# A change to a kernel

A Trainium2 kernel in raw Bass. Each change is traced through the code before it is run; then its result is given, and at the end why.

## The inputs

From the reference program:

~~~python
kernel_name = 'mk_gnn_preln_d2_gnn_r8_14eea4'
~~~

The reference program's inputs, by name, type and shape:

~~~text
x: float32 [12500, 32]
src: int32 [400000]
dst: int32 [400000]
edge_attr_32: float32 [400000, 32]
edge_attr_4: float32 [400000, 4]
edge_weight: float32 [400000]
L1_gnn_W1: float32 [32, 64]
L1_gnn_b1: float32 [64]
L1_gnn_W2: float32 [64, 256]
L1_gnn_b2: float32 [256]
L1_gnn_si_w0: float32 [8, 8]
L1_gnn_si_w1: float32 [8, 8]
~~~

## The kernel

This version passes the check below. Parts that the changes do not touch are left out, as marked.

~~~python
from contextlib import ExitStack
import concourse.bass as bass
from concourse import mybir
P = 128
G = 5
SUP = G * P
HALF = SUP // 2
WIN = 64
RING = 4
MUL = 8
D = 4 * MUL
HID = 64
BLK = MUL * MUL
WN = 4 * BLK
HV = (MUL // 2) * 3 * MUL
PEG = 3
GB = 8
JG = 4
EPS = 1e-5
F32 = mybir.dt.float32
BF16 = mybir.dt.bfloat16
I32 = mybir.dt.int32
ALU = mybir.AluOpType
ACT = mybir.ActivationFunctionType
AX = mybir.AxisListType.X
def largest_divisor(n, most):
    return max(k for k in range(1, most + 1) if n % k == 0)
def gnn_two_layers(nc, x, src_t, src_flat, dst_flat, dst_t, ew_t, sh_t, ft, w1_2, b1_2, w2_aug, si_mat, iota,
                   lane, blocks, ident, sel, out):
    N = x.shape[0]
    S = src_t.shape[0]
    T = S * G
    NP = largest_divisor(N, 125)
    J = N // NP
    GR = J // JG
    GU = largest_divisor(GR, 5)
    SPP = largest_divisor(S, 125)
    SK = S // SPP
    FULL = S // RING
    NWIN = -(-N // WIN)
    AW = NWIN * WIN + WIN
    NC = -(-N // (GB * P))
    KD = NC * GB * D
    assert NC * D <= 512
    assert J % JG == 0 and FULL >= 2 and GU >= 2
    def uses(r):
        return FULL + (1 if r < S % RING else 0)
    def pool_tiles(r):
        return G - 1 if r < PEG else G
    def before(b, r, k):
        return b + (r - k) // RING, (r - k) % RING
    with ExitStack() as ctx:
        def sb(name, shape, dt=F32):
            return ctx.enter_context(nc.sbuf_tensor(name, shape, dt))
        def psum(name, shape):
            return ctx.enter_context(nc.psum_tensor(name, shape, F32))
        def sem(name):
            return ctx.enter_context(nc.semaphore(name))
        def sems(name):
            return [sem(f"{name}{r}") for r in range(RING)]
        h0_dram = nc.dram_tensor("h0_table", [N, D], F32).ap()
        h1_dram = nc.dram_tensor("h1_table", [N, D], F32).ap()
        base_dram = nc.dram_tensor("base_table", [S], I32).ap()
        span_dram = nc.dram_tensor("span_table", [S], I32).ap()
# ... lines 65 to 72 left out
        fold_ps = w_ps[:].rearrange("p q k n -> p (q k) n")
        acc = sb("acc", [D, AW])
        x_sb = sb("x_sb", [NP, J * D])
        big = sb("big", [P, max(J * D, SK * SUP, KD)])
        st_sum, st_neg, st_var = (sb(n, [NP, J]) for n in ("st_sum", "st_neg", "st_var"))
        st_eps, st_std, st_inv = (sb(n, [NP, J]) for n in ("st_eps", "st_std", "st_inv"))
        stage_flat = sb("stage", [P, max(GU * NP, J * D, 3 * KD // 2)])
        stage = stage_flat[:, 0:GU * NP].rearrange("p (k n) -> p k n", k=GU)
        feat = sb("feat", [P, max(GU, PEG), JG * D])
        rel_sb = sb("rel_sb", [P, T])
        base_row, span_row = sb("base_row", [1, S], I32), sb("span_row", [1, S], I32)
        span_max = sb("span_max", [1, 1], I32)
        base_bc = sb("base_bc", [P, S], I32)
        least, most = sb("least", [SPP, SK]), sb("most", [SPP, SK])
        least_i, span_i = sb("least_i", [SPP, SK], I32), sb("span_i", [SPP, SK], I32)
# ... lines 88 to 96 left out
        si_raw, si_sb = sb("si_raw", [JG * D, JG * D]), sb("si_sb", [JG * D, JG * D])
# ... lines 98 to 112 left out
        table = big[:, 0:KD]
# ... lines 114 to 119 left out
        x_in, dst_in, dstt_in, const_in = (
            sem(n) for n in ("x_in", "dst_in", "dstt_in", "const_in"))
        reduced, table_ready, tab_out, tab_in, rel_ready = (
            sem(n) for n in ("reduced", "table_ready", "tab_out", "tab_in", "rel_ready"))
        cleared, ones_set, pads_set = sem("cleared"), sem("ones_set"), sem("pads_set")
        norm_step, var_ready, std_ready, h_ready, h_out = (
            sem(n) for n in ("norm_step", "var_ready", "std_ready", "h_ready", "h_out"))
        act_staged, dve_staged, folded, added = ([sem(f"{n}{layer}") for layer in (0, 1)] for n in (
            "act_staged", "dve_staged", "folded", "added"))
        res_out = sem("res_out")
        si_scaled, feat_staged, turned, turned_copied, si_done, si_added = (
            sem(n) for n in ("si_scaled", "feat_staged", "turned", "turned_copied", "si_done", "si_added"))
        idx0_in, z0_in, ew_in = sems("idx0_in"), sems("z0_in"), sems("ew_in")
        msg0_ready, sum0_ready, acc0_done = sem("msg0_ready"), sem("sum0_ready"), sem("acc0_done")
        keys_in = [sem(f"keys_in{r}") for r in range(PEG)]
        table_padded, table_in, split_act, split_dve = (
            sem(n) for n in ("table_padded", "table_in", "split_act", "split_dve"))
# ... lines 137 to 141 left out
        prod_step, msg1_ready, sum1_ready, sum1_copied, total1_ready, acc1_done = (
            sem(n) for n in ("prod_step", "msg1_ready", "sum1_ready", "sum1_copied", "total1_ready", "acc1_done"))
        def supertiles(eng, body, lag=0):
            for s in range(RING):
                body(0, s, s)
            with eng.Fori(1, FULL) as b:
                for r in range(RING):
                    body(b, r, None)
            for s in range(FULL * RING, S + lag):
                body(s // RING, s % RING, s)
        def groups(eng, body):
            for k in range(GU):
                body(k, k, True)
            if GR > GU:
                with eng.Fori(1, GR // GU) as g:
                    for k in range(GU):
                        body(g * GU + k, k, False)
        span_ready = sem("span_ready")
        wide_free, wide_in, wide_z = ([sem(f"{n}{layer}") for layer in (0, 1)] for n in ("wide_free", "wide_in", "wide_z"))
        wide_step, wide_hot, wide_sum = ([sem(f"{n}{layer}") for layer in (0, 1)] for n in ("wide_step", "wide_hot", "wide_sum"))
        wide_added = [sem("wide_added0"), sem("wide_added1")]
        wide_partial, wide_copied = sem("wide_partial"), sem("wide_copied")
        def if_wide(eng):
            eng.wait_ge(span_ready, 1)
            return eng.If(eng.value_load(span_max[0:1, 0:1], min_val=0, max_val=N - 1) >= WIN)
        block = ctx.enter_context(nc.Block())
        @block.sync
        def _(sp):
            sp.dma_start(big[0:SPP, 0:SK * SUP].bitcast(I32),
                         dst_flat.rearrange("(p e) -> p e", p=SPP)).then_inc(dst_in, 16)
            sp.dma_start(x_sb[:], x.rearrange("(p j) d -> p (j d)", p=NP)).then_inc(x_in, 16)
            sp.dma_start(rel_sb[:].bitcast(I32), dst_t).then_inc(dstt_in, 16)
            for to, of in ((iota_sb, iota), (lane_sb, lane), (block_sb, blocks), (id_sb, ident), (sel_sb, sel), (w1_sb, w1_2), (b1_sb, b1_2),
                           (w2_sb, w2_aug), (si_raw, si_mat)):
                sp.dma_start(to[:], of).then_inc(const_in, 16)
            sp.wait_ge(table_ready, 2)
            sp.dma_start(base_dram.rearrange("(p k) -> p k", p=SPP), least_i[:]).then_inc(tab_out, 16)
            sp.dma_start(span_dram.rearrange("(p k) -> p k", p=SPP), span_i[:]).then_inc(tab_out, 16)
            sp.wait_ge(tab_out, 32)
            sp.dma_start(base_row[:], base_dram.rearrange("(a s) -> a s", a=1)).then_inc(tab_in, 16)
            sp.dma_start(span_row[:], span_dram.rearrange("(a s) -> a s", a=1)).then_inc(tab_in, 16)
            sp.dma_start(base_bc[:], base_dram.rearrange("(a s) -> a s", a=1).to_broadcast([P, S])
                         ).then_inc(tab_in, 16)
            sp.wait_ge(h_ready, 1)
            sp.dma_start(h0_dram.rearrange("(p j) d -> p (j d)", p=NP), big[0:NP, 0:J * D]).then_inc(h_out, 16)
            whole = N // P * P
            sp.wait_ge(h_out, 16)
            sp.wait_ge(table_padded, 1)
            sp.dma_start(table[:, 0:whole // P * D].rearrange("a (k d) -> a k d", d=D),
                         h0_dram[0:whole].rearrange("(k a) d -> a k d", a=P)).then_inc(table_in, 16)
            if whole < N:
                sp.dma_start(table[0:N - whole, whole // P * D:(whole // P + 1) * D], h0_dram[whole:N]
                             ).then_inc(table_in, 16)
            def load0(b, r, s):
                n = b * RING + r
                if s is None or s >= RING:
                    sp.wait_ge(z0_in[r], b * 16 * pool_tiles(r))
                    sp.nop(nofuse=True)
                    sp.wait_ge(msg0_ready, n - RING + 1)
                    sp.nop(nofuse=True)
                sp.dma_start(idx[:, r, :], src_t[n]).then_inc(idx0_in[r], 16)
                sp.dma_start(ew_sb[:, r, :], ew_t[n]).then_inc(ew_in[r], 16)
                if r < PEG:
                    sp.dma_start(key_in[:, r, :], src_flat[n, :, (G - 1) * P:G * P].to_broadcast([P, P])
                                 ).then_inc(keys_in[r], 16)
            supertiles(sp, load0)
            def wide_loads(layer, loads):
                with if_wide(sp):
                    with sp.Fori(0, S) as n:
                        sp.wait_ge(wide_free[layer], n + 1)
                        for to, of in loads:
                            sp.dma_start(to, of[n]).then_inc(wide_in[layer], 16)
                    sp.wait_ge(wide_free[layer], S + 1)
            wide_loads(0, [(idx[:, 0, :], src_t), (ew_sb[:, 0, :], ew_t)])
            sp.wait_ge(h_ready, 2)
            sp.dma_start(h1_dram.rearrange("(p j) d -> p (j d)", p=NP), big[0:NP, 0:J * D]).then_inc(h_out, 16)
            def load1(b, r, s):
                n = b * RING + r
                if s is not None and s < RING:
                    sp.wait_ge(z0_in[r], uses(r) * 16 * pool_tiles(r))
                else:
                    sp.wait_ge(z1_in[r], b * 16 * G)
                sp.dma_start(idx[:, r, :], src_t[n]).then_inc(idx1_in[r], 16)
                if s is None or s >= RING:
                    sp.wait_ge(hidpre_ready, n - RING + 1)
                sp.dma_start(ft_sb[0:2 * D, r, :], ft[n]).then_inc(ft_in[r], 16)
                if s is None or s >= RING:
                    sp.wait_ge(msg1_ready, n - RING + 1)
                sp.dma_start(sh_sb[:, r].rearrange("p g c -> p (g c)"), sh_t[n]).then_inc(sh_in[r], 16)
# ... lines 231 to 236 left out
        def _(pool):
            pool.memset(acc[:], 0.0).then_inc(cleared, 1)
            pool.wait_ge(cleared, 1)
            pool.memset(ft_sb[2 * D:], 0.0).then_inc(cleared, 1)
            pool.wait_ge(cleared, 2)
            pool.memset(hid[HID:], 0.0).then_inc(cleared, 1)
            pool.wait_ge(cleared, 3)
            pool.memset(hid[HID:HID + 1], 1.0).then_inc(ones_set, 1)
            def gathers(rows, idx_in, z_in, used, tiles):
                def gather(b, r, s):
                    n = b * RING + r
                    pool.wait_ge(idx_in[r], (b + 1) * 16)
                    if s is None or s >= RING:
                        pool.nop(nofuse=True)
                        pool.wait_ge(used, n - RING + 1)
                    pool.nop(nofuse=True)
                    for u in range(tiles(r)):
                        pool.indirect_dma_start(
                            z[:, r, u, :], None, rows,
                            bass.IndirectOffsetOnAxis(ap=idx[:, r, u:u + 1], axis=0)).then_inc(z_in[r], 16)
                return gather
            pool.wait_ge(ones_set, 1)
            pool.nop(nofuse=True)
            pool.wait_ge(h_out, 16)
            pool.nop(nofuse=True)
            supertiles(pool, gathers(h0_dram, idx0_in, z0_in, sum0_ready, pool_tiles))
            def wide_gathers(layer, rows, loads):
                with if_wide(pool):
                    with pool.Fori(0, S) as n:
                        pool.wait_ge(wide_in[layer], (n + 1) * 16 * loads)
                        pool.nop(nofuse=True)
                        for u in range(G):
                            pool.indirect_dma_start(
                                z[:, 0, u, :], None, rows,
                                bass.IndirectOffsetOnAxis(ap=idx[:, 0, u:u + 1], axis=0)).then_inc(wide_z[layer], 16)
            wide_gathers(0, h0_dram, 2)
            pool.wait_ge(folded[0], GR)
            pool.memset(prod2[:, :, :, HV + 3 * MUL:P], 0.0).then_inc(pads_set, 1)
            pool.wait_ge(pads_set, 1)
            pool.memset(acc[:], 0.0).then_inc(cleared, 1)
            pool.wait_ge(h_out, 32)
            pool.nop(nofuse=True)
            supertiles(pool, gathers(h1_dram, idx1_in, z1_in, msg1_ready, lambda r: G))
            wide_gathers(1, h1_dram, 3)
        assert JG * D == P and G == 5 and 4 * WN == 1024
        def stage_columns(op, n, k, js, staged):
            for j in js:
                col = acc[:, 0:N].rearrange("r (p j) -> r j p", p=NP)[:, bass.ds(n * JG + j, 1), :]
                last = op(stage[j * D:(j + 1) * D, k:k + 1], col)
            last.then_inc(staged, 1)
        @block.scalar
        def _(act):
            act.wait_ge(var_ready, 1)
            nc.scalar.activation(st_std[:], st_eps[:], ACT.Sqrt).then_inc(std_ready, 1)
            act.wait_ge(const_in, 16 * 9)
            nc.scalar.activation(si_sb[:], si_raw[:], ACT.Copy, scale=MUL ** -0.5).then_inc(si_scaled, 1)
            act.wait_ge(table_in, 16 * (1 + (N % P > 0)))
            flat = parts.rearrange("p t c b d -> p t (c b d)")
            nc.scalar.activation(flat[:, 0], table, ACT.Copy).then_inc(split_act, 1)
            act.wait_ge(split_dve, 1)
            nc.scalar.activation(flat[:, 1], table, ACT.Copy).then_inc(split_act, 1)
            act.wait_ge(acc0_done, S)
            with if_wide(act):
                act.wait_ge(wide_free[0], S + 1)
            def act_stages(staged, folded):
                def stage_half(n, k, first):
                    if not first:
                        act.wait_ge(folded, n - GU + 1)
                        act.nop(nofuse=True)
                    stage_columns(lambda to, of: nc.scalar.activation(to, of, ACT.Copy), n, k, (0, 1), staged)
                groups(act, stage_half)
            act_stages(act_staged[0], folded[0])
            act.wait_ge(var_ready, 2)
            nc.scalar.activation(st_std[:], st_eps[:], ACT.Sqrt).then_inc(std_ready, 1)
            act.wait_ge(h_ready, 2)
            def stage_feat(n, k, first):
                if not first:
                    act.wait_ge(turned, n - GU + 1)
                    act.nop(nofuse=True)
                nc.scalar.activation(feat[0:NP, k], big[0:NP, bass.ds(n * JG * D, JG * D)], ACT.Copy
                                     ).then_inc(feat_staged, 1)
            def copy_turned(n, k, first):
                act.wait_ge(turned, n + 1)
                if not first:
                    act.nop(nofuse=True)
                    act.wait_ge(si_done, n - GU + 1)
                nc.scalar.activation(stage[:, k], fold_ps[:, k, 0:NP], ACT.Copy
                                     ).then_inc(turned_copied, 1)
            def si_copies(n, k, first):
                stage_feat(n, k, first)
                copy_turned(n, k, first)
            groups(act, si_copies)
            def relu_halves(q):
                nc.scalar.activation(hid[0:HID, q, 0:HALF], hp_ps[0:HID, 0:HALF], ACT.Relu, bias=b1_sb[0:HID])
                nc.scalar.activation(hid[0:HID, q, HALF:SUP], hp_ps[HID:P, 0:HALF], ACT.Relu,
                                     bias=b1_sb[HID:P]).then_inc(hid_ready, 1)
# ... lines 333 to 361 left out
        def _(pe):
# ... lines 363 to 383 left out
            def wide_sums(layer, before, sums):
                with if_wide(pe):
                    with pe.Fori(0, S) as n:
                        before(n)
                        with pe.Fori(0, NWIN) as w:
                            pe.wait_ge(wide_hot[layer], n * NWIN + w + 1)
                            pe.nop(nofuse=True)
                            sums(n * NWIN + w).then_inc(wide_sum[layer], 1)
            def wide_sums0(turn):
                for u in range(G):
                    mm = pe.matmul(total0_ps, z[:, 0, u, :], onehot[:, 0, u, :],
                                   start=(u == 0), stop=(u == G - 1))
                return mm
            wide_sums(0, lambda n: None, wide_sums0)
            pe.wait_ge(const_in, 16 * 9)
            def folds(layer):
                def fold(n, k, first):
                    pe.wait_ge(act_staged[layer], n + 1)
                    pe.wait_ge(dve_staged[layer], n + 1)
                    if not first:
                        pe.wait_ge(added[layer], n - GU + 1)
                    pe.matmul(fold_ps[0:NP, k, 0:P], stage[:, k], id_sb[:], start=True, stop=True
                              ).then_inc(folded[layer], 1)
                groups(pe, fold)
            folds(0)
            pe.wait_ge(si_scaled, 1)
            pe.wait_ge(ones_set, 1)
            def self_interaction(n, k, first):
                pe.wait_ge(feat_staged, n + 1)
                if first:
                    pe.wait_ge(added[0], GR)
                else:
                    pe.wait_ge(si_added, n - GU + 1)
                pe.transpose(fold_ps[:, k, 0:NP], feat[0:NP, k], id_sb[0:NP, 0:NP]).then_inc(turned, 1)
                pe.wait_ge(turned_copied, n + 1)
                pe.matmul(fold_ps[0:NP, k, P:2 * P], stage[:, k], si_sb[:],
                          start=True, stop=True).then_inc(si_done, 1)
            groups(pe, self_interaction)
            def hidden(r):
                return pe.matmul(hp_ps[:, 0:HALF], w1_sb[:], ft_sb[:, r, :], start=True, stop=True)
            def weights(q, meanwhile=lambda: None):
                for u in (4, 0, 1, 2, 3):
                    if u == 3:
                        meanwhile()
                    mm = pe.matmul(wts_ps[q][:, u, :], hid[:, q, u * P:(u + 1) * P], w2_sb[:],
                                   start=True, stop=True)
                return mm
# ... lines 431 to 470 left out
            def wide_weights(n):
# ... lines 472 to 476 left out
                weights(0).then_inc(wts_ready, 1)
            def wide_sums1(turn):
                window_sums(0).then_inc(wide_partial, 1)
                pe.wait_ge(wide_copied, turn + 1)
                pe.nop(nofuse=True)
                return product_sums(1)
            wide_sums(1, wide_weights, wide_sums1)
            folds(1)
        @block.vector
        def _(dve):
            dve.wait_ge(dst_in, 16)
            dst_s = big[0:SPP, 0:SK * SUP].bitcast(I32).rearrange("p (k e) -> p k e", k=SK)
            nc.vector.tensor_reduce(least[:], dst_s, AX, ALU.min).then_inc(reduced, 1)
            nc.vector.tensor_reduce(most[:], dst_s, AX, ALU.max).then_inc(reduced, 1)
            dve.wait_ge(reduced, 2)
            nc.vector.tensor_copy(least_i[:], least[:]).then_inc(table_ready, 1)
            nc.vector.tensor_tensor(span_i[:], most[:], least[:], ALU.subtract).then_inc(table_ready, 1)
            nodes = [NP, J, D]
            def view(t):
                return t[0:NP, 0:J * D].rearrange("p (j d) -> p j d", d=D)
            def norm(turn):
                step = 4 * turn
                nc.vector.tensor_reduce(st_sum[:], view(x_sb), AX, ALU.add).then_inc(norm_step, 1)
                dve.wait_ge(norm_step, step + 1)
                nc.vector.tensor_scalar(st_neg[:], st_sum[:], -1.0 / D, None, ALU.mult).then_inc(norm_step, 1)
                dve.wait_ge(norm_step, step + 2)
                nc.vector.tensor_tensor(view(big), view(x_sb), st_neg[:].unsqueeze(2).to_broadcast(nodes),
                                        ALU.add).then_inc(norm_step, 1)
                dve.wait_ge(norm_step, step + 3)
                nc.vector.tensor_tensor(view(stage_flat), view(big), view(big), ALU.mult).then_inc(norm_step, 1)
                dve.wait_ge(norm_step, step + 4)
                nc.vector.tensor_reduce(st_var[:], view(stage_flat), AX, ALU.add).then_inc(reduced, 1)
                dve.wait_ge(reduced, 3 + turn * 2)
                nc.vector.tensor_scalar(st_eps[:], st_var[:], 1.0 / D, EPS, ALU.mult, ALU.add).then_inc(var_ready, 1)
                dve.wait_ge(std_ready, 1 + turn)
                nc.vector.reciprocal(st_inv[:], st_std[:]).then_inc(reduced, 1)
                dve.wait_ge(reduced, 4 + turn * 2)
                nc.vector.scalar_tensor_tensor(view(big), view(big), 0.0,
                                               st_inv[:].unsqueeze(2).to_broadcast(nodes),
                                               ALU.max, ALU.mult).then_inc(h_ready, 1)
            dve.wait_ge(x_in, 16)
            norm(0)
            dve.wait_ge(dstt_in, 16)
            dve.wait_ge(tab_in, 48)
            nc.vector.tensor_tensor(rel_sb[:].rearrange("p (s g) -> p s g", g=G),
                                    rel_sb[:].bitcast(I32).rearrange("p (s g) -> p s g", g=G),
                                    base_bc[:].unsqueeze(2).to_broadcast([P, S, G]),
                                    ALU.subtract).then_inc(rel_ready, 1)
            nc.vector.tensor_reduce(span_max[:], span_row[:], AX, ALU.max).then_inc(span_ready, 1)
            dve.wait_ge(rel_ready, 1)
            dve.wait_ge(const_in, 16 * 9)
            dve.wait_ge(h_out, 16)
            nc.vector.memset(table[:, N // P * D:KD], 0.0).then_inc(table_padded, 1)
            flat = parts.rearrange("p t c b d -> p t (c b d)")
            dve.wait_ge(split_act, 1)
            nc.vector.tensor_tensor(table, table, flat[:, 0], ALU.subtract).then_inc(split_dve, 1)
            dve.wait_ge(split_act, 2)
            nc.vector.tensor_tensor(flat[:, 2], table, flat[:, 1], ALU.subtract).then_inc(split_dve, 1)
            def tile_columns(t, n):
                return t[:, bass.ds(n * G, G)]
            def one_hots(n, r):
                return nc.vector.tensor_tensor(
                    onehot[:, r], iota_sb[:].unsqueeze(1).to_broadcast([P, G, WIN]),
                    tile_columns(rel_sb, n).unsqueeze(2).to_broadcast([P, G, WIN]), ALU.is_equal)
            def take_sums(n, s, ready, done, total_ps):
                base = dve.value_load(base_row[0:1, bass.ds(n, 1)], min_val=0, max_val=N - 1)
                dve.wait_ge(ready, n + 1)
# ... lines 544 to 595 left out
            def wide_supertiles(layer, before, last_add, total_ps):
                free, stepped, hot, summed = wide_free[layer], wide_step[layer], wide_hot[layer], wide_sum[layer]
                added = wide_added[layer]
                with if_wide(dve):
                    dve.wait_ge(last_add, S)
                    dve.nop(nofuse=True)
                    dve.engine_nop().then_inc(free, 1)
                    with dve.Fori(0, S) as n:
                        dve.wait_ge(wide_z[layer], (n + 1) * 16 * G)
                        dve.nop(nofuse=True)
                        before(n)
                        rel = tile_columns(rel_sb, n)
                        nc.vector.tensor_scalar(wide_near[:], rel, float(WIN), float(2 * AW), ALU.is_lt, ALU.mult
                                                ).then_inc(stepped, 1)
                        nc.vector.tensor_tensor(wide_dst[:], rel, base_bc[:, bass.ds(n, 1)].to_broadcast([P, G]),
                                                ALU.add).then_inc(stepped, 1)
                        dve.wait_ge(stepped, n * 3 + 2)
                        nc.vector.tensor_tensor(wide_dst[:], wide_dst[:], wide_near[:], ALU.add).then_inc(stepped, 1)
                        dve.wait_ge(stepped, n * 3 + 3)
                        dve.nop(nofuse=True)
                        with dve.Fori(0, NWIN) as w:
                            turn = n * NWIN + w
                            nc.vector.tensor_tensor(
                                onehot[:, 0], iota_sb[:].unsqueeze(1).to_broadcast([P, G, WIN]),
                                wide_dst[:].unsqueeze(2).to_broadcast([P, G, WIN]), ALU.is_equal).then_inc(hot, 1)
                            dve.wait_ge(summed, turn + 1)
                            dve.nop(nofuse=True)
                            nc.vector.tensor_scalar(wide_dst[:], wide_dst[:], float(-WIN), None, ALU.add
                                                    ).then_inc(added, 1)
                            at = acc[:, bass.ds(w * WIN, WIN)]
                            nc.vector.tensor_tensor(at, at, total_ps, ALU.add).then_inc(added, 1)
                            dve.wait_ge(added, turn * 2 + 2)
                            dve.nop(nofuse=True)
                        dve.engine_nop().then_inc(free, 1)
# ... lines 630 to 633 left out
            wide_supertiles(0, wide_messages0, acc0_done, total0_ps)
            def group_columns(n):
                return x_sb[:, bass.ds(n * JG * D, JG * D)]
            def dve_folds(layer):
                def stage_half(n, k, first):
                    if not first:
                        dve.wait_ge(folded[layer], n - GU + 1)
                        dve.nop(nofuse=True)
                    stage_columns(nc.vector.tensor_copy, n, k, (2, 3), dve_staged[layer])
                def add(n, k):
                    dve.wait_ge(folded[layer], n + 1)
                    nc.vector.tensor_tensor(group_columns(n), group_columns(n), fold_ps[0:NP, k, 0:JG * D],
                                            ALU.add).then_inc(added[layer], 1)
                def step(n, k, first):
                    stage_half(n, k, first)
                    if not first or k >= 2:
                        add(n - 2, (k - 2) % GU)
                groups(dve, step)
                for n in (GR - 2, GR - 1):
                    add(n, n % GU)
                dve.wait_ge(added[layer], GR)
            dve.wait_ge(acc0_done, S)
            dve_folds(0)
            norm(1)
            def add_si(n, k, first):
                dve.wait_ge(si_done, n + 1)
                nc.vector.tensor_tensor(group_columns(n), group_columns(n), fold_ps[0:NP, k, P:P + JG * D],
                                        ALU.add).then_inc(si_added, 1)
            groups(dve, add_si)
            STEPS = 6
            def products(n, r, q, meanwhile):
                def step(i):
                    dve.wait_ge(prod_step, n * STEPS + i)
                wts = wts_ps[q]
                s_in, v_in = z[:, r, :, 0:MUL], z[:, r, :, MUL:D]
                sh0, sh1 = sh_sb[:, r, :, 0:1], sh_sb[:, r, :, 1:4]
                nc.vector.tensor_tensor(vsh[:], v_in.rearrange("p g (i m) -> p g i m", m=3),
                                        sh1.unsqueeze(2).to_broadcast([P, G, MUL, 3]), ALU.mult).then_inc(prod_step, 1)
                nc.vector.tensor_tensor(coef[:, :, MUL:], z[:, r], sh0.to_broadcast([P, G, D]),
                                        ALU.mult).then_inc(prod_step, 1)
                meanwhile()
                step(1)
                nc.vector.tensor_reduce(coef[:, :, 0:MUL], vsh[:], AX, ALU.add).then_inc(prod_step, 1)
                dve.wait_ge(wts_ready, n + 1)
                nc.vector.tensor_tensor(p011[:], wts[:, :, 2 * BLK:3 * BLK].rearrange("p g (i o) -> p g i o", i=MUL),
                                        s_in.unsqueeze(3).to_broadcast([P, G, MUL, MUL]), ALU.mult).then_inc(prod_step, 1)
                step(2)
                coef_v = coef[:, :, 2 * MUL:].rearrange("p g (i m) -> p g i m", m=3)
                for m in range(3):
                    last = nc.vector.tensor_tensor(
                        p101[:, :, :, m * MUL:(m + 1) * MUL],
                        wts[:, :, 3 * BLK:].rearrange("p g (i o) -> p g i o", i=MUL),
                        coef_v[:, :, :, m:m + 1].to_broadcast([P, G, MUL, MUL]), ALU.mult)
                last.then_inc(prod_step, 1)
                step(3)
                nc.vector.tensor_tensor(
                    prod1[:, q], wts[:, :, 0:2 * BLK].rearrange("p g (i o) -> p g i o", o=MUL),
                    coef[:, :, 0:2 * MUL].unsqueeze(3).to_broadcast([P, G, 2 * MUL, MUL]),
                    ALU.mult).then_inc(wts_used, 1)
                step(4)
                nc.vector.tensor_reduce(t011[:], p011[:].rearrange("p g i o -> p g o i"), AX, ALU.add
                                        ).then_inc(prod_step, 1)
                step(5)
                nc.vector.tensor_tensor(prod2[:, q, :, 0:HV].rearrange("p g (i c) -> p g i c", i=MUL // 2),
                                        p101[:, :, 0:MUL // 2], p101[:, :, MUL // 2:], ALU.add)
                step(6)
                nc.vector.tensor_tensor(prod2[:, q, :, HV:HV + 3 * MUL].rearrange("p g (m o) -> p g m o", m=3),
                                        t011[:].unsqueeze(2).to_broadcast([P, G, 3, MUL]),
                                        sh1.unsqueeze(3).to_broadcast([P, G, 3, MUL]), ALU.mult).then_inc(msg1_ready, 1)
# ... lines 703 to 715 left out
            def wide_messages1(n):
                dve.wait_ge(wide_in[1], (n + 1) * 48)
                products(n + S, 0, 0, lambda: None)
            wide_supertiles(1, wide_messages1, acc1_done, total1_ps[1])
            dve.wait_ge(acc1_done, S)
            dve_folds(1)
def kernel(**inputs):
    import numpy as np
    import concourse.bacc as bacc
    from concourse.bass_utils import run_bass_kernel_spmd
    a = {k: np.ascontiguousarray(v) for k, v in inputs.items()}
    N, E = a["x"].shape[0], a["src"].shape[0]
    S = E // SUP
# ... lines 729 to 749 left out
    arrays = {
# ... lines 751 to 759 left out
        "iota": np.tile(np.arange(WIN, dtype=np.float32), (P, 1)),
        "lane": np.arange(P, dtype=np.float32)[:, None],
        "blocks": np.tile(np.arange(GB, dtype=np.float32) * P, (P, 1)),
# ... lines 763 to 767 left out
    for name, v in arrays.items():
        v = np.ascontiguousarray(v)
        sent[f"in_{name}"] = v
        args.append(nc.dram_tensor(f"in_{name}", v.shape, mybir.dt.from_np(v.dtype), kind="ExternalInput").ap())
    args.append(nc.dram_tensor("out_0", (N, D), F32, kind="ExternalOutput").ap())
# ... lines 773 to 776 left out
~~~

## The check

Each version is built for the chip and then run in the instruction-level simulator with its race detector on. The run must end, and the outputs must be finite and agree with the reference within bounds. A version can fail by a data race, a semaphore race, a deadlock, NaN or inf, wrong values, a read of memory that it has not written, or a refusal by the build. The simulator fills memory that was never written with NaN and refuses most reads of bytes that still belong to an earlier tile.

## Change 1, to the kernel above

~~~diff
--- before.py
+++ after.py
@@ -34,6 +34,7 @@
     J = N // NP
     GR = J // JG
     GU = largest_divisor(GR, 5)
+    CH = GR // GU
     SPP = largest_divisor(S, 125)
     SK = S // SPP
     FULL = S // RING
@@ -73,12 +74,14 @@
         fold_ps = w_ps[:].rearrange("p q k n -> p (q k) n")
         acc = sb("acc", [D, AW])
         x_sb = sb("x_sb", [NP, J * D])
-        big = sb("big", [P, max(J * D, SK * SUP, KD)])
+        big = sb("big", [P, max(J * D, KD)])
         st_sum, st_neg, st_var = (sb(n, [NP, J]) for n in ("st_sum", "st_neg", "st_var"))
         st_eps, st_std, st_inv = (sb(n, [NP, J]) for n in ("st_eps", "st_std", "st_inv"))
-        stage_flat = sb("stage", [P, max(GU * NP, J * D, 3 * KD // 2)])
+        stage_flat = sb("stage", [P, max(GU * NP, 3 * KD // 2)])
+        squares = sb("squares", [NP, J * D])
         stage = stage_flat[:, 0:GU * NP].rearrange("p (k n) -> p k n", k=GU)
         feat = sb("feat", [P, max(GU, PEG), JG * D])
+        dst_sb = sb("dst_sb", [SPP, SK * SUP], I32)
         rel_sb = sb("rel_sb", [P, T])
         base_row, span_row = sb("base_row", [1, S], I32), sb("span_row", [1, S], I32)
         span_max = sb("span_max", [1, 1], I32)
@@ -122,10 +125,10 @@
         reduced, table_ready, tab_out, tab_in, rel_ready = (
             sem(n) for n in ("reduced", "table_ready", "tab_out", "tab_in", "rel_ready"))
         cleared, ones_set, pads_set = sem("cleared"), sem("ones_set"), sem("pads_set")
-        norm_step, var_ready, std_ready, h_ready, h_out = (
-            sem(n) for n in ("norm_step", "var_ready", "std_ready", "h_ready", "h_out"))
-        act_staged, dve_staged, folded, added = ([sem(f"{n}{layer}") for layer in (0, 1)] for n in (
-            "act_staged", "dve_staged", "folded", "added"))
+        norm_step, var_step, var_ready, std_ready, h_ready, h_out = (
+            sem(n) for n in ("norm_step", "var_step", "var_ready", "std_ready", "h_ready", "h_out"))
+        act_staged, pool_staged, folded, added = ([sem(f"{n}{layer}") for layer in (0, 1)] for n in (
+            "act_staged", "pool_staged", "folded", "added"))
         res_out = sem("res_out")
         si_scaled, feat_staged, turned, turned_copied, si_done, si_added = (
             sem(n) for n in ("si_scaled", "feat_staged", "turned", "turned_copied", "si_done", "si_added"))
@@ -151,11 +154,17 @@
                 body(s // RING, s % RING, s)
         def groups(eng, body):
             for k in range(GU):
-                body(k, k, True)
+                body(k, k, True, 0)
             if GR > GU:
                 with eng.Fori(1, GR // GU) as g:
                     for k in range(GU):
-                        body(g * GU + k, k, False)
+                        body(g * GU + k, k, False, g)
+        assert JG * D == P and G == 5 and 4 * WN == 1024
+        def stage_columns(op, n, k, js, staged):
+            for j in js:
+                col = acc[:, 0:N].rearrange("r (p j) -> r j p", p=NP)[:, bass.ds(n * JG + j, 1), :]
+                last = op(stage[j * D:(j + 1) * D, k:k + 1], col)
+            last.then_inc(staged, 1)
         span_ready = sem("span_ready")
         wide_free, wide_in, wide_z = ([sem(f"{n}{layer}") for layer in (0, 1)] for n in ("wide_free", "wide_in", "wide_z"))
         wide_step, wide_hot, wide_sum = ([sem(f"{n}{layer}") for layer in (0, 1)] for n in ("wide_step", "wide_hot", "wide_sum"))
@@ -167,31 +176,36 @@
         block = ctx.enter_context(nc.Block())
         @block.sync
         def _(sp):
-            sp.dma_start(big[0:SPP, 0:SK * SUP].bitcast(I32),
+            sp.dma_start(x_sb[:], x.rearrange("(p j) d -> p (j d)", p=NP)).then_inc(x_in, 16)
+            sp.dma_start(dst_sb[:],
                          dst_flat.rearrange("(p e) -> p e", p=SPP)).then_inc(dst_in, 16)
-            sp.dma_start(x_sb[:], x.rearrange("(p j) d -> p (j d)", p=NP)).then_inc(x_in, 16)
             sp.dma_start(rel_sb[:].bitcast(I32), dst_t).then_inc(dstt_in, 16)
             for to, of in ((iota_sb, iota), (lane_sb, lane), (block_sb, blocks), (id_sb, ident), (sel_sb, sel), (w1_sb, w1_2), (b1_sb, b1_2),
                            (w2_sb, w2_aug), (si_raw, si_mat)):
                 sp.dma_start(to[:], of).then_inc(const_in, 16)
-            sp.wait_ge(table_ready, 2)
-            sp.dma_start(base_dram.rearrange("(p k) -> p k", p=SPP), least_i[:]).then_inc(tab_out, 16)
-            sp.dma_start(span_dram.rearrange("(p k) -> p k", p=SPP), span_i[:]).then_inc(tab_out, 16)
-            sp.wait_ge(tab_out, 32)
-            sp.dma_start(base_row[:], base_dram.rearrange("(a s) -> a s", a=1)).then_inc(tab_in, 16)
-            sp.dma_start(span_row[:], span_dram.rearrange("(a s) -> a s", a=1)).then_inc(tab_in, 16)
-            sp.dma_start(base_bc[:], base_dram.rearrange("(a s) -> a s", a=1).to_broadcast([P, S])
-                         ).then_inc(tab_in, 16)
-            sp.wait_ge(h_ready, 1)
-            sp.dma_start(h0_dram.rearrange("(p j) d -> p (j d)", p=NP), big[0:NP, 0:J * D]).then_inc(h_out, 16)
-            whole = N // P * P
-            sp.wait_ge(h_out, 16)
-            sp.wait_ge(table_padded, 1)
-            sp.dma_start(table[:, 0:whole // P * D].rearrange("a (k d) -> a k d", d=D),
-                         h0_dram[0:whole].rearrange("(k a) d -> a k d", a=P)).then_inc(table_in, 16)
-            if whole < N:
-                sp.dma_start(table[0:N - whole, whole // P * D:(whole // P + 1) * D], h0_dram[whole:N]
-                             ).then_inc(table_in, 16)
+            def store_features(turn, dram):
+                for c in range(CH):
+                    sp.wait_ge(h_ready, turn * CH + c + 1)
+                    cols = slice(c * J // CH * D, (c + 1) * J // CH * D)
+                    sp.dma_start(dram.rearrange("(p j) d -> p (j d)", p=NP)[:, cols], big[0:NP, cols]).then_inc(h_out, 16)
+            store_features(0, h0_dram)
+            def load_tables():
+                whole = N // P * P
+                sp.wait_ge(h_out, 16 * CH)
+                sp.wait_ge(table_padded, 1)
+                sp.dma_start(table[:, 0:whole // P * D].rearrange("a (k d) -> a k d", d=D),
+                             h0_dram[0:whole].rearrange("(k a) d -> a k d", a=P)).then_inc(table_in, 16)
+                if whole < N:
+                    sp.dma_start(table[0:N - whole, whole // P * D:(whole // P + 1) * D], h0_dram[whole:N]
+                                 ).then_inc(table_in, 16)
+                sp.wait_ge(table_ready, 2)
+                sp.dma_start(base_dram.rearrange("(p k) -> p k", p=SPP), least_i[:]).then_inc(tab_out, 16)
+                sp.dma_start(span_dram.rearrange("(p k) -> p k", p=SPP), span_i[:]).then_inc(tab_out, 16)
+                sp.wait_ge(tab_out, 32)
+                sp.dma_start(base_row[:], base_dram.rearrange("(a s) -> a s", a=1)).then_inc(tab_in, 16)
+                sp.dma_start(span_row[:], span_dram.rearrange("(a s) -> a s", a=1)).then_inc(tab_in, 16)
+                sp.dma_start(base_bc[:], base_dram.rearrange("(a s) -> a s", a=1).to_broadcast([P, S])
+                             ).then_inc(tab_in, 16)
             def load0(b, r, s):
                 n = b * RING + r
                 if s is None or s >= RING:
@@ -204,6 +218,8 @@
                 if r < PEG:
                     sp.dma_start(key_in[:, r, :], src_flat[n, :, (G - 1) * P:G * P].to_broadcast([P, P])
                                  ).then_inc(keys_in[r], 16)
+                if s == RING - 1:
+                    load_tables()
             supertiles(sp, load0)
             def wide_loads(layer, loads):
                 with if_wide(sp):
@@ -213,8 +229,7 @@
                             sp.dma_start(to, of[n]).then_inc(wide_in[layer], 16)
                     sp.wait_ge(wide_free[layer], S + 1)
             wide_loads(0, [(idx[:, 0, :], src_t), (ew_sb[:, 0, :], ew_t)])
-            sp.wait_ge(h_ready, 2)
-            sp.dma_start(h1_dram.rearrange("(p j) d -> p (j d)", p=NP), big[0:NP, 0:J * D]).then_inc(h_out, 16)
+            store_features(1, h1_dram)
             def load1(b, r, s):
                 n = b * RING + r
                 if s is not None and s < RING:
@@ -257,7 +272,7 @@
                 return gather
             pool.wait_ge(ones_set, 1)
             pool.nop(nofuse=True)
-            pool.wait_ge(h_out, 16)
+            pool.wait_ge(h_out, 16 * CH)
             pool.nop(nofuse=True)
             supertiles(pool, gathers(h0_dram, idx0_in, z0_in, sum0_ready, pool_tiles))
             def wide_gathers(layer, rows, loads):
@@ -270,20 +285,26 @@
                                 z[:, 0, u, :], None, rows,
                                 bass.IndirectOffsetOnAxis(ap=idx[:, 0, u:u + 1], axis=0)).then_inc(wide_z[layer], 16)
             wide_gathers(0, h0_dram, 2)
+            def pool_stages(layer):
+                pool.wait_ge((acc0_done, acc1_done)[layer], S)
+                with if_wide(pool):
+                    pool.wait_ge(wide_free[layer], S + 1)
+                def stage_half(n, k, first, g):
+                    if not first:
+                        pool.wait_ge(folded[layer], n - GU + 1)
+                        pool.nop(nofuse=True)
+                    stage_columns(pool.tensor_copy, n, k, (2, 3), pool_staged[layer])
+                groups(pool, stage_half)
+            pool_stages(0)
             pool.wait_ge(folded[0], GR)
             pool.memset(prod2[:, :, :, HV + 3 * MUL:P], 0.0).then_inc(pads_set, 1)
             pool.wait_ge(pads_set, 1)
             pool.memset(acc[:], 0.0).then_inc(cleared, 1)
-            pool.wait_ge(h_out, 32)
+            pool.wait_ge(h_out, 32 * CH)
             pool.nop(nofuse=True)
             supertiles(pool, gathers(h1_dram, idx1_in, z1_in, msg1_ready, lambda r: G))
             wide_gathers(1, h1_dram, 3)
-        assert JG * D == P and G == 5 and 4 * WN == 1024
-        def stage_columns(op, n, k, js, staged):
-            for j in js:
-                col = acc[:, 0:N].rearrange("r (p j) -> r j p", p=NP)[:, bass.ds(n * JG + j, 1), :]
-                last = op(stage[j * D:(j + 1) * D, k:k + 1], col)
-            last.then_inc(staged, 1)
+            pool_stages(1)
         @block.scalar
         def _(act):
             act.wait_ge(var_ready, 1)
@@ -299,7 +320,7 @@
             with if_wide(act):
                 act.wait_ge(wide_free[0], S + 1)
             def act_stages(staged, folded):
-                def stage_half(n, k, first):
+                def stage_half(n, k, first, g):
                     if not first:
                         act.wait_ge(folded, n - GU + 1)
                         act.nop(nofuse=True)
@@ -308,24 +329,26 @@
             act_stages(act_staged[0], folded[0])
             act.wait_ge(var_ready, 2)
             nc.scalar.activation(st_std[:], st_eps[:], ACT.Sqrt).then_inc(std_ready, 1)
-            act.wait_ge(h_ready, 2)
-            def stage_feat(n, k, first):
+            def stage_feat(n, k, first, g):
+                if k == 0:
+                    act.wait_ge(h_ready, g + CH + 1)
+                    if not first:
+                        act.nop(nofuse=True)
                 if not first:
                     act.wait_ge(turned, n - GU + 1)
                     act.nop(nofuse=True)
                 nc.scalar.activation(feat[0:NP, k], big[0:NP, bass.ds(n * JG * D, JG * D)], ACT.Copy
                                      ).then_inc(feat_staged, 1)
-            def copy_turned(n, k, first):
+            def copy_turned(n, k):
                 act.wait_ge(turned, n + 1)
-                if not first:
-                    act.nop(nofuse=True)
-                    act.wait_ge(si_done, n - GU + 1)
                 nc.scalar.activation(stage[:, k], fold_ps[:, k, 0:NP], ACT.Copy
                                      ).then_inc(turned_copied, 1)
-            def si_copies(n, k, first):
-                stage_feat(n, k, first)
-                copy_turned(n, k, first)
+            def si_copies(n, k, first, g):
+                stage_feat(n, k, first, g)
+                if not first or k >= 1:
+                    copy_turned(n - 1, (k - 1) % GU)
             groups(act, si_copies)
+            copy_turned(GR - 1, GU - 1)
             def relu_halves(q):
                 nc.scalar.activation(hid[0:HID, q, 0:HALF], hp_ps[0:HID, 0:HALF], ACT.Relu, bias=b1_sb[0:HID])
                 nc.scalar.activation(hid[0:HID, q, HALF:SUP], hp_ps[HID:P, 0:HALF], ACT.Relu,
@@ -397,9 +420,9 @@
             wide_sums(0, lambda n: None, wide_sums0)
             pe.wait_ge(const_in, 16 * 9)
             def folds(layer):
-                def fold(n, k, first):
+                def fold(n, k, first, g):
                     pe.wait_ge(act_staged[layer], n + 1)
-                    pe.wait_ge(dve_staged[layer], n + 1)
+                    pe.wait_ge(pool_staged[layer], n + 1)
                     if not first:
                         pe.wait_ge(added[layer], n - GU + 1)
                     pe.matmul(fold_ps[0:NP, k, 0:P], stage[:, k], id_sb[:], start=True, stop=True
@@ -408,17 +431,21 @@
             folds(0)
             pe.wait_ge(si_scaled, 1)
             pe.wait_ge(ones_set, 1)
-            def self_interaction(n, k, first):
+            def self_interaction(n, k):
+                pe.wait_ge(turned_copied, n + 1)
+                pe.matmul(fold_ps[0:NP, k, P:2 * P], stage[:, k], si_sb[:],
+                          start=True, stop=True).then_inc(si_done, 1)
+            def turn(n, k, first, g):
                 pe.wait_ge(feat_staged, n + 1)
                 if first:
                     pe.wait_ge(added[0], GR)
                 else:
                     pe.wait_ge(si_added, n - GU + 1)
                 pe.transpose(fold_ps[:, k, 0:NP], feat[0:NP, k], id_sb[0:NP, 0:NP]).then_inc(turned, 1)
-                pe.wait_ge(turned_copied, n + 1)
-                pe.matmul(fold_ps[0:NP, k, P:2 * P], stage[:, k], si_sb[:],
-                          start=True, stop=True).then_inc(si_done, 1)
-            groups(pe, self_interaction)
+                if not first or k >= 1:
+                    self_interaction(n - 1, (k - 1) % GU)
+            groups(pe, turn)
+            self_interaction(GR - 1, GU - 1)
             def hidden(r):
                 return pe.matmul(hp_ps[:, 0:HALF], w1_sb[:], ft_sb[:, r, :], start=True, stop=True)
             def weights(q, meanwhile=lambda: None):
@@ -484,38 +511,47 @@
             folds(1)
         @block.vector
         def _(dve):
+            def view(t):
+                return t[0:NP, 0:J * D].rearrange("p (j d) -> p j d", d=D)
+            def centre(first, count, step, ready, at):
+                def columns(t):
+                    return view(t)[:, bass.ds(first, count), :]
+                def column_stats(t):
+                    return t[:, bass.ds(first, count)]
+                dve.wait_ge(ready, at)
+                nc.vector.tensor_reduce(column_stats(st_sum), columns(x_sb), AX, ALU.add).then_inc(norm_step, 1)
+                dve.wait_ge(norm_step, step + 1)
+                nc.vector.tensor_scalar(column_stats(st_neg), column_stats(st_sum), -1.0 / D, None, ALU.mult
+                                        ).then_inc(norm_step, 1)
+                dve.wait_ge(norm_step, step + 2)
+                nc.vector.tensor_tensor(columns(big), columns(x_sb),
+                                        column_stats(st_neg).unsqueeze(2).to_broadcast([NP, count, D]),
+                                        ALU.add).then_inc(norm_step, 1)
+                dve.wait_ge(norm_step, step + 3)
+                nc.vector.tensor_tensor(columns(squares), columns(big), columns(big), ALU.mult).then_inc(norm_step, 1)
+            def normalise(turn, step):
+                dve.wait_ge(norm_step, step)
+                nc.vector.tensor_reduce(st_var[:], view(squares), AX, ALU.add).then_inc(var_step, 1)
+                dve.wait_ge(var_step, turn * 2 + 1)
+                nc.vector.tensor_scalar(st_eps[:], st_var[:], 1.0 / D, EPS, ALU.mult, ALU.add).then_inc(var_ready, 1)
+                dve.wait_ge(std_ready, 1 + turn)
+                nc.vector.reciprocal(st_inv[:], st_std[:]).then_inc(var_step, 1)
+                dve.wait_ge(var_step, turn * 2 + 2)
+                for c in range(CH):
+                    cols = slice(c * J // CH, (c + 1) * J // CH)
+                    nc.vector.scalar_tensor_tensor(
+                        view(big)[:, cols], view(big)[:, cols], 0.0,
+                        st_inv[:, cols].unsqueeze(2).to_broadcast([NP, J // CH, D]),
+                        ALU.max, ALU.mult).then_inc(h_ready, 1)
+            centre(0, J, 0, x_in, 16)
+            normalise(0, 4)
             dve.wait_ge(dst_in, 16)
-            dst_s = big[0:SPP, 0:SK * SUP].bitcast(I32).rearrange("p (k e) -> p k e", k=SK)
+            dst_s = dst_sb[:].rearrange("p (k e) -> p k e", k=SK)
             nc.vector.tensor_reduce(least[:], dst_s, AX, ALU.min).then_inc(reduced, 1)
             nc.vector.tensor_reduce(most[:], dst_s, AX, ALU.max).then_inc(reduced, 1)
             dve.wait_ge(reduced, 2)
             nc.vector.tensor_copy(least_i[:], least[:]).then_inc(table_ready, 1)
             nc.vector.tensor_tensor(span_i[:], most[:], least[:], ALU.subtract).then_inc(table_ready, 1)
-            nodes = [NP, J, D]
-            def view(t):
-                return t[0:NP, 0:J * D].rearrange("p (j d) -> p j d", d=D)
-            def norm(turn):
-                step = 4 * turn
-                nc.vector.tensor_reduce(st_sum[:], view(x_sb), AX, ALU.add).then_inc(norm_step, 1)
-                dve.wait_ge(norm_step, step + 1)
-                nc.vector.tensor_scalar(st_neg[:], st_sum[:], -1.0 / D, None, ALU.mult).then_inc(norm_step, 1)
-                dve.wait_ge(norm_step, step + 2)
-                nc.vector.tensor_tensor(view(big), view(x_sb), st_neg[:].unsqueeze(2).to_broadcast(nodes),
-                                        ALU.add).then_inc(norm_step, 1)
-                dve.wait_ge(norm_step, step + 3)
-                nc.vector.tensor_tensor(view(stage_flat), view(big), view(big), ALU.mult).then_inc(norm_step, 1)
-                dve.wait_ge(norm_step, step + 4)
-                nc.vector.tensor_reduce(st_var[:], view(stage_flat), AX, ALU.add).then_inc(reduced, 1)
-                dve.wait_ge(reduced, 3 + turn * 2)
-                nc.vector.tensor_scalar(st_eps[:], st_var[:], 1.0 / D, EPS, ALU.mult, ALU.add).then_inc(var_ready, 1)
-                dve.wait_ge(std_ready, 1 + turn)
-                nc.vector.reciprocal(st_inv[:], st_std[:]).then_inc(reduced, 1)
-                dve.wait_ge(reduced, 4 + turn * 2)
-                nc.vector.scalar_tensor_tensor(view(big), view(big), 0.0,
-                                               st_inv[:].unsqueeze(2).to_broadcast(nodes),
-                                               ALU.max, ALU.mult).then_inc(h_ready, 1)
-            dve.wait_ge(x_in, 16)
-            norm(0)
             dve.wait_ge(dstt_in, 16)
             dve.wait_ge(tab_in, 48)
             nc.vector.tensor_tensor(rel_sb[:].rearrange("p (s g) -> p s g", g=G),
@@ -525,7 +561,7 @@
             nc.vector.tensor_reduce(span_max[:], span_row[:], AX, ALU.max).then_inc(span_ready, 1)
             dve.wait_ge(rel_ready, 1)
             dve.wait_ge(const_in, 16 * 9)
-            dve.wait_ge(h_out, 16)
+            dve.wait_ge(h_out, 16 * CH)
             nc.vector.memset(table[:, N // P * D:KD], 0.0).then_inc(table_padded, 1)
             flat = parts.rearrange("p t c b d -> p t (c b d)")
             dve.wait_ge(split_act, 1)
@@ -634,28 +670,17 @@
             wide_supertiles(0, wide_messages0, acc0_done, total0_ps)
             def group_columns(n):
                 return x_sb[:, bass.ds(n * JG * D, JG * D)]
-            def dve_folds(layer):
-                def stage_half(n, k, first):
-                    if not first:
-                        dve.wait_ge(folded[layer], n - GU + 1)
-                        dve.nop(nofuse=True)
-                    stage_columns(nc.vector.tensor_copy, n, k, (2, 3), dve_staged[layer])
-                def add(n, k):
-                    dve.wait_ge(folded[layer], n + 1)
-                    nc.vector.tensor_tensor(group_columns(n), group_columns(n), fold_ps[0:NP, k, 0:JG * D],
-                                            ALU.add).then_inc(added[layer], 1)
-                def step(n, k, first):
-                    stage_half(n, k, first)
-                    if not first or k >= 2:
-                        add(n - 2, (k - 2) % GU)
-                groups(dve, step)
-                for n in (GR - 2, GR - 1):
-                    add(n, n % GU)
-                dve.wait_ge(added[layer], GR)
-            dve.wait_ge(acc0_done, S)
-            dve_folds(0)
-            norm(1)
-            def add_si(n, k, first):
+            def add_folded(layer, n, k):
+                dve.wait_ge(folded[layer], n + 1)
+                nc.vector.tensor_tensor(group_columns(n), group_columns(n), fold_ps[0:NP, k, 0:JG * D],
+                                        ALU.add).then_inc(added[layer], 1)
+            def add0(n, k, first, g):
+                add_folded(0, n, k)
+                if k == GU - 1:
+                    centre(g * (GU * JG), GU * JG, g * 4 + 4, added[0], n + 1)
+            groups(dve, add0)
+            normalise(1, 4 * (1 + CH))
+            def add_si(n, k, first, g):
                 dve.wait_ge(si_done, n + 1)
                 nc.vector.tensor_tensor(group_columns(n), group_columns(n), fold_ps[0:NP, k, P:P + JG * D],
                                         ALU.add).then_inc(si_added, 1)
@@ -717,8 +742,7 @@
                 dve.wait_ge(wide_in[1], (n + 1) * 48)
                 products(n + S, 0, 0, lambda: None)
             wide_supertiles(1, wide_messages1, acc1_done, total1_ps[1])
-            dve.wait_ge(acc1_done, S)
-            dve_folds(1)
+            groups(dve, lambda n, k, first, g: add_folded(1, n, k))
 def kernel(**inputs):
     import numpy as np
     import concourse.bacc as bacc
~~~

### Trace

**Step 1. Hunks in order.**
- `CH = GR // GU` is added as the number of column chunks.
- `big` loses its `SK * SUP` term and `stage_flat` its `J * D` term; `squares` and `dst_sb` are new SBUF tensors.
- `var_step` is added; `dve_staged` becomes `pool_staged`.
- `groups` passes a fourth argument, `g`; `stage_columns` moves up.
- SP: `x` loads first, `dst` goes to `dst_sb`, the h store becomes `CH` DMAs, and the `table`/`base`/`span` traffic moves into `load_tables`, called from `load0` at `s == RING - 1`.
- - Pool: `h_out` thresholds scale by `CH`; `pool_stages` copies columns of `acc` into `stage`.
- ACT: waits for `h_ready` per chunk; `copy_turned` lags by one.
- PE: folds wait for `pool_staged`; `self_interaction` lags by one.
- DVE: `norm` splits into `centre` and `normalise`; the `dst` reduction follows them; `dve_folds` becomes plain adds.

**Step 2. New buffers.** `big` held the `dst` table and then the centred values; now `dst_sb` is written by SP under `dst_in` and read after `dve.wait_ge(dst_in, 16)`. `squares` is written in `centre` and read in `normalise` after `dve.wait_ge(norm_step, step)`. Each has its writer before its first read. The SBUF total depends on N, S and declarations left out, so it cannot be formed.

**Step 3. First normalisation by hand.** `centre(0, J, 0, x_in, 16)` waits for 16 on `x_in`, then increments `norm_step` four times, waiting for 1, 2 and 3 between. `normalise(0, 4)` waits for 4, reduces, `var_step` = 1; `var_ready` = 1; ACT takes `act.wait_ge(var_ready, 1)` and writes `st_std`, `std_ready` = 1; the reciprocal makes `var_step` = 2. Then `CH` instructions raise `h_ready` from 0 to `CH`. All operands start at partition 0 in SBUF. The waits between dependent DVE instructions matter, since the Trainium skill (VectorE page) says the drain does not make a same-engine read-after-write safe; each dependent pair here has its wait.

**Step 4. Store of h0.** `store_features(0, h0_dram)` waits for `h_ready` at 1, 2, ..., `CH`, and issues one DMA each, so `h_out` ends at `16 * CH`. The consumers on SP, Pool and DVE all wait for that full total, and the second turn's stores come later. As the DMA page of the Trainium skill asks, only the full count is used. The column slices `c * J // CH * D` cover 0 to `J * D`: J = `JG * GR` is a multiple of `CH`, because `GU` divides `GR`.

**Step 5. DVE after the normalisation.** The order printed is: `dve.wait_ge(dst_in, 16)`, two reductions, `reduced` = 2, `table_ready` = 2, then `dve.wait_ge(dstt_in, 16)` and `dve.wait_ge(tab_in, 48)`. Only past that wait come `rel_sb`, `span_max`, `dve.wait_ge(rel_ready, 1)`, `dve.wait_ge(const_in, 16 * 9)`, `dve.wait_ge(h_out, 16 * CH)` and `nc.vector.memset(table[:, N // P * D:KD], 0.0).then_inc(table_padded, 1)`. So `table_padded` reaches 1 only after `tab_in` has reached 48.

**Step 6. SP after the store.** `supertiles(sp, load0)` runs s = 0, 1, 2, 3. For these `s >= RING` is false, so no waits stand there; each issues its `idx` and `ew_sb` loads and, for r < 3, the `key_in` load. At s = 3, `s == RING - 1` holds and `load_tables()` runs: `sp.wait_ge(h_out, 16 * CH)` is met by step 4. The next line is `sp.wait_ge(table_padded, 1)`. After it come the `table` DMAs, `sp.wait_ge(table_ready, 2)`, the two stores under `tab_out`, `sp.wait_ge(tab_out, 32)`, and only then the three DMAs that increment `tab_in` to 48.

Question: can SP pass `table_padded` before it issues the `tab_in` DMAs? Before the change the `tab_in` DMAs stood ahead of the `table_padded` wait, so DVE could run on. The move reverses them. `tab_in` is raised nowhere else: its three increments are these DMAs. `table_padded` is raised by the one DVE memset.

At this point `tab_in` = 0 and `table_padded` = 0. DVE stands at `tab_in >= 48`, which needs SP past `table_padded >= 1`; SP stands there and needs DVE past `tab_in >= 48`. The Trainium overview page says each engine has its own instruction stream and program counter and meets the others only through semaphores, so neither queue reaches around its wait. The cycle closes on every schedule.

**Step 7. Could a left-out line free it?** The omitted DVE lines inside `take_sums` and the layers are emitted after the memset in DVE's stream. For ACT, the printed first waits include `table_in`, which is raised by DMAs behind SP's blocked wait. Pool's gathers may start, as `h_out` is complete, but a later one waits for `sum0_ready`, whose work needs the one-hots of DVE. No printed line on another engine raises either semaphore.

**Step 8. Anything earlier than the block?** The accesses before it are the input loads, the first normalisation, the h0 stores, the `dst` reduction and the first gathers. `big` is read by the stores only after `h_ready`, and its next writer is the memset that is never reached. `key_in`'s location is in lines left out, so an overlap there cannot be judged.

**Step 9. Later places, briefly.** `pool.tensor_copy` reads `acc` and writes `stage`, both SBUF, which is legal for GpSimd. `act.wait_ge(h_ready, g + CH + 1)` gives `CH + 1` at g = 0 and `2 * CH` at g = `CH - 1`, matching `normalise(1, ...)`. `centre(..., g * 4 + 4, ...)` gives bases 4, 8, ..., `4 * CH`, and `normalise` waits for `4 * (1 + CH)`; these agree. The lagged `turn` lets PE write slot k of `fold_ps` while ACT may read slot k - 1; whether they share a bank rests on the omitted declaration of `w_ps`. None of this is reached.

**Step 10. Weighing.** The possible bank overlap in step 9 lies far behind the cycle of step 6, which does not depend on timing or input values. The forecast is that SP and DVE will block on `table_padded` and `tab_in`, and that the run will stop without an output.

Verdict before the run: it deadlocks (chance of passing: 2 in 100).

### Result

The version deadlocked.

~~~text
DeadlockException: Deadlock detected!
simulate(): machine quiescent with 9 timeline(s) still parked — deadlock:
  Core 0: DVE waits for SP, SP waits for DVE.
  The program has branches, so an instruction said to be still to come may never run.
  Core 0: DVE is stuck at I-2460 (TensorTensor, kernel.py:557): tab_in (Sem107) is 0 and must be >= 48. SP I-93 (DMACopy, kernel.py:205) would add 16, but comes 4 instructions after I-87, where SP is stuck; 2 more instructions would add to it.
  Core 0: SP is stuck at I-87 (DMACopy, kernel.py:196): table_padded (Sem151) is 0 and must be >= 1. DVE I-2465 (Memset, kernel.py:565) would add 1, but comes 3 instructions after I-2460, where DVE is stuck.
  Core 0: PE is stuck at I-1610 (EventSemaphore, just before kernel.py:394): split_dve (Sem154) is 0 and must be >= 2. DVE I-2467 (TensorTensor, kernel.py:568) would add 1, but comes 4 instructions after I-2460, where DVE is stuck; 1 more instruction would add to it.
  Core 0: ACT is stuck at I-1127 (Activation, kernel.py:316): table_in (Sem152) is 0 and must be >= 32. SP I-87 (DMACopy, kernel.py:196) would add 16, but SP is stuck at it; 1 more instruction would add to it.
  Core 0: PL is stuck at I-470 (EventSemaphore): idx0_in0 (Sem133) is 16 and must be >= 32. SP I-117 (DMACopy, kernel.py:216) would add 16, but comes 14 instructions af
~~~

## Trying a fix

Step 6 found this cycle: DVE I-2460 has `tab_in` 0 of 48, and SP I-87 has `table_padded` 0 of 1. One wait must move ahead. Raising `table_padded` before DVE waits for `tab_in` keeps the change's order in `load_tables`.

~~~diff
--- before.py
+++ after.py
@@ -553,4 +553,6 @@
             nc.vector.tensor_copy(least_i[:], least[:]).then_inc(table_ready, 1)
             nc.vector.tensor_tensor(span_i[:], most[:], least[:], ALU.subtract).then_inc(table_ready, 1)
+            dve.wait_ge(h_out, 16 * CH)
+            nc.vector.memset(table[:, N // P * D:KD], 0.0).then_inc(table_padded, 1)
             dve.wait_ge(dstt_in, 16)
             dve.wait_ge(tab_in, 48)
@@ -562,6 +564,4 @@
             dve.wait_ge(rel_ready, 1)
             dve.wait_ge(const_in, 16 * 9)
-            dve.wait_ge(h_out, 16 * CH)
-            nc.vector.memset(table[:, N // P * D:KD], 0.0).then_inc(table_padded, 1)
             flat = parts.rearrange("p t c b d -> p t (c b d)")
             dve.wait_ge(split_act, 1)
~~~

DVE raises `table_ready` to 2 and `table_padded` to 1 before it waits for `tab_in`, so SP can reach all three DMAs behind that count. The memset still follows the full `h_out` total, so no store of `big` is still reading. Counts and space stay as they were. The remaining risk is a second fault in the Pool staging, the lagged transposes or the chunked normalisation, none of which has run; their printed waits agree, so a pass is likely. Chance of passing: 80 in 100.

The patched version passed the check.

The pass confirms that the memset may stand ahead of the `tab_in` wait, and no later fault showed; the patched version was not run on a chip. The patch cures the fault and keeps `load_tables` in the change's order. The moved `h_out` wait adds no order for the DVE work behind `tab_in`, since SP issues the `tab_in` DMAs after its own `h_out` wait. The forecast's "none of which has run" is false for `normalise(0, 4)`, whose chunks had run. Its "One wait must move ahead" is not exact either: the patch moves the increment of `table_padded` ahead of DVE's `tab_in` wait, and moving SP's `table_padded` wait back behind the `tab_in` DMAs would open the cycle too.

## Why change 1 failed

Two engines deadlock when each waits for an increment that stands behind the other's wait. The rule comes from the code's wait order, with the overview page of the Trainium skill: engines run their own streams and meet only through semaphores. In the passing kernel SP issued the three `tab_in` DMAs ahead of its `table_padded` wait, and that order protected these lines. By the rule a chip would hang too (not run).

The trace in hindsight. The trace's forecast was right: steps 5 and 6 decided it, by setting the DVE order against SP's path at s = 3. Step 7 names `sum0_ready` for a later Pool gather, but `gather` waits for `idx_in` first, and the message has Pool at `idx0_in0`. Step 8's list of the accesses before the block is incomplete: it leaves out Pool's memsets of `acc`, `ft_sb` and `hid` and ACT's write of `si_sb`. Step 8 left the place of `key_in`, and step 9 the bank of `fold_ps`, to lines left out. The patched version keeps the loads and the lagged `turn` and passed the simulator.

To carry over. When waits and instructions that raise semaphores are reordered on one engine's queue, list each wait and check that the increment it needs does not stand, on another engine, behind a wait that only a later instruction of this queue can meet, directly or through further engines.
